# A change to a kernel

A Trainium2 kernel in raw Bass. Each change is traced through the code before it is run; then its result is given, and at the end why.

## The inputs

From the reference program:

~~~python
kernel_name = 'mk_decoder_postln_d2_seqx_r8_8bd1a4'
~~~

The reference program's inputs, by name, type and shape:

~~~text
x: float32 [2, 512, 128]
ctx_1024: float32 [2, 77, 128]
L0_attn_w_attn: float32 [384, 128]
L0_attn_b_attn: float32 [384]
L0_attn_w_proj: float32 [128, 128]
L0_attn_b_proj: float32 [128]
L0_xattn_Wq: float32 [128, 128]
L0_xattn_Wk: float32 [128, 128]
L0_xattn_Wv: float32 [128, 128]
L0_xattn_Wo: float32 [128, 128]
L0_xattn_lambda_param: float32 []
L0_xattn_ln1_g: float32 [128]
L0_xattn_ln1_b: float32 [128]
L0_xattn_ln2_g: float32 [128]
L0_xattn_ln2_b: float32 [128]
L0_xattn_ffn_w1: float32 [128, 512]
L0_xattn_ffn_b1: float32 [512]
L0_xattn_ffn_w2: float32 [512, 128]
L0_xattn_ffn_b2: float32 [128]
L0_ffn_Wr: float32 [128, 8]
L0_ffn_br: float32 [8]
L0_ffn_W1: float32 [8, 128, 128]
L0_ffn_b1: float32 [8, 128]
L0_ffn_W2: float32 [8, 128, 128]
L0_ffn_b2: float32 [8, 128]
L1_attn_time_decay: float32 [128]
L1_attn_time_first: float32 [128]
L1_attn_time_mix_k: float32 [1, 1, 128]
L1_attn_time_mix_v: float32 [1, 1, 128]
L1_attn_time_mix_r: float32 [1, 1, 128]
L1_attn_Wk: float32 [128, 128]
L1_attn_Wv: float32 [128, 128]
L1_attn_Wr: float32 [128, 128]
L1_attn_Wo: float32 [128, 128]
L1_xattn_Wq: float32 [128, 128]
L1_xattn_bq: float32 [128]
L1_xattn_Wk: float32 [128, 128]
L1_xattn_bk: float32 [128]
L1_xattn_Wv: float32 [128, 128]
L1_xattn_bv: float32 [128]
L1_xattn_Wo: float32 [128, 128]
L1_xattn_bo: float32 [128]
L1_ffn_w1_w: float32 [512, 128]
L1_ffn_w1_s: float32 [512]
L1_ffn_w2_w: float32 [512, 128]
L1_ffn_w2_s: float32 [512]
L1_ffn_h1_w: float32 [512, 512]
L1_ffn_h1_s: float32 [512]
L1_ffn_h2_w: float32 [512, 512]
L1_ffn_h2_s: float32 [512]
L1_ffn_w3_w: float32 [128, 512]
L1_ffn_w3_s: float32 [128]
~~~

## The kernel

This version passes the check below. Parts that the changes do not touch are left out, as marked.

~~~python
from contextlib import ExitStack
import concourse.bass as bass
from concourse import mybir
F32 = mybir.dt.float32
BF16 = mybir.dt.bfloat16
U32 = mybir.dt.uint32
ALU = mybir.AluOpType
ACT = mybir.ActivationFunctionType
AX = mybir.AxisListType
P = 128
NB = 2
T = 512
TT = T // P
NKEY = 77
NE = 8
TOPK = 2
NF = 4
EPS = 1e-5
VW = 32
H0, D0 = 16, 8
HX = (8, 16)
# ... lines 22 to 24 left out
NS = len(QPART)
# ... lines 26 to 28 left out
G = 4
NG0 = H0 // G
FIRST = {"q": 1, "val": 1, "split": 3, "stack": 16 * NS, "msc": TT * HX[0] // G, "mx": TT * HX[0] // G, "mt": 1,
# ... lines 32 to 39 stand in the diff
EXP_UNITS = [[(h, 0, 0)] for h in range(G)] + [[(h, 3, 0), (h, 1, 128)] for h in range(G)] \
    + [[(0, 2, 0), (1, 2, 256)], [(2, 2, 0), (3, 2, 256)]]
NX = len(EXP_UNITS)
DIAGONALS = [(T, 1)] * G + [(P, 2)] * G + [(256, 2)] * 2
# ... lines 44 to 49 stand in the diff
        items += [(n + j / NM, "max", n, j) for j in range(NM)]
# ... lines 51 to 65 stand in the diff
    def cross(L):
        groups = HX[L] // G
        out = [((f"cross_query{L}",), 11.0)]
        out += [((f"cross_max{L}", i, g), 0.5) for i in range(TT) for g in range(groups)]
        out += [((f"cross_rowmax{L}",), 7.0)]
        for g in range(groups + 1):
            if g < groups:
                out += [((f"cross_score{L}", G * g + k), 0.6) for k in (0, 1)]
            if g:
                out.append(((f"cross_values{L}", g - 1), 0.8))
            if g < groups:
                out += [((f"cross_score{L}", G * g + k), 0.6) for k in (2, 3)]
            if g:
                out += [((f"cross_den{L}", g - 1), 0.4), ((f"cross_div{L}", g - 1), 0.4)]
        return out + [((f"cross_out{L}",), 4.0)]
# ... lines 81 to 95 stand in the diff
        def sb(name, shape, dt=F32):
            return ctx.enter_context(nc.sbuf_tensor(name, shape, dt))
        def sem(name):
            return ctx.enter_context(nc.semaphore(name))
        def sems(name):
            return [sem(f"{name}_{b}") for b in range(NB)]
        w = {}
        for name, (shape, _) in LOADS.items():
# ... lines 104 to 106 left out
        center, mean, ident = (w["const"][:, P * i:P * (i + 1)] for i in range(3))
# ... lines 108 to 110 left out
        col = {name: w["cols"][:, i:i + n] for name, i, n in COLS}
# ... lines 112 to 114 left out
        qe = pair("qe", [P, T])
# ... lines 116 to 119 left out
        kstack = pair("kstack", [P, H0, T], BF16)
        work = pair("work", [P, 1792])
# ... lines 122 to 124 left out
        v0 = sb("v0", [P, NB, TT, H0, VW])
        probs = sb("probs", [P, NPROB, T])
        mx = pair("mx", [P, TT * H0])
        mt = pair("mt", [64, 2, P])
        mp = pair("mp", [64, 3, P], BF16)
        wmix = [sb(f"wmix{i}", [P, 2, P]) for i in range(3)]
        omm = sb("omm", [P, 3])
# ... lines 132 to 138 left out
        wh = [v0[:, i, :, :, :].rearrange("p a h c -> p (a h c)").rearrange("p (k n) -> p k n", k=NF)
              for i in range(2)]
        qx = [kstack[b][:, 0:8, :] for b in range(NB)]
# ... lines 142 to 147 stand in the diff
            parts = area[:, 2 * n:2 * n + 3 * n // 2].bitcast(BF16).rearrange("p (i t) -> p i t", i=3)
            return area[:, 0:n], area[:, n:2 * n], parts
        q_split = [split_tiles(work[b], T) for b in range(NB)]
        k_split = [split_tiles(wide[b], T) for b in range(NB)]
        kx_split = [(z[L][:, 0:NB * NKEY], z[L][:, NB * NKEY:2 * NB * NKEY],
                     qe[L][:, 0:3 * NB * NKEY // 2].bitcast(BF16).rearrange("p (i t) -> p i t", i=3))
                    for L in range(2)]
        psum = ctx.enter_context(nc.psum_tensor("psum", [P, 8, 512], F32))
        def bank(i):
# ... lines 157 to 164 stand in the diff
        s_load = {name: sem("load_" + name) for name in LOAD_GROUPS}
        def loaded(engine, name):
            group = next(g for g, names in LOAD_GROUPS.items() if name in names)
            n = len(LOAD_GROUPS[group]) if group != "x" else NB
            engine.wait_ge(s_load[group], 16 * n)
# ... lines 170 to 178 left out
        s_kx_val = sem("kx_value")
# ... lines 180 to 183 left out
        s_wmix = sem("wmix")
        s_small = sem("small")
        s_param = sem("param")
# ... lines 187 to 193 left out
        s_exp = sem("exp_done")
        s_mask = sem("masked")
        s_pv = sem("values_done")
        s_den = sem("denominators")
        s_rec = sem("reciprocal")
        s_div = sem("divided")
        s_proj = sems("projected")
        s_wh = sem("load_wh")
        s_z, s_cent, s_sq, s_var, s_rstd, s_aff, s_x = (
            sems(n) for n in ("residual", "centered", "squared", "variance", "rstd", "gained", "state"))
# ... lines 204 to 212 left out
                              "expert_gelu", "expert_down"))
        s_rk, s_rcp, s_rscan, s_rpool, s_rexp, s_rout = (
            sems(n) for n in ("mix_proj", "mix_copied", "mix_dve", "mix_pool", "mix_exp", "mix_out"))
# ... lines 216 to 226 stand in the diff
            def load(name):
                group = next(g for g, names in LOAD_GROUPS.items() if name in names)
                sp.dma_start(w[name][:], dram[name]).then_inc(s_load[group], 16)
            for name in ("x", "qk", "cols", "const"):
                if name == "x":
                    for b in range(NB):
                        sp.dma_start(state(b), dram["x"][:, T * b:T * (b + 1)]).then_inc(s_load["x"], 16)
# ... lines 234 to 238 left out
            def stack(dst, parts, which, d, done, split, n, value, m):
                for part in range(3):
                    if part == 0:
                        sp.wait_ge(value, m)
                    else:
                        sp.wait_ge(split, n + part + 1)
                    for s in range(NS):
                        if which[s] == part:
                            sp.dma_start(dst[d * s:d * (s + 1)], parts[:, part, :]).then_inc(done, 16)
            for u in range(2 * NB):
                b, is_key = u // 2, u % 2
                if u % 2 == 0:
                    sp.wait_ge(s_vzero, b + 1)
                else:
                    sp.wait_ge(s_zero, 8 * b + 1)
                if is_key:
# ... lines 255 to 277 stand in the diff
                              x_split[b], L * FIRST["split"], x_val[b], L + 1)
                    if step == f"cross_rowmax{L}":
                        q = qx[b] if L == 0 else qstack[b]
                        for i in range(3):
                            if i == 0:
                                sp.wait_ge(x_mval[b], L + 1)
# ... lines 284 to 290 stand in the diff
            sp.wait_ge(s_store, 16 * NB)
        @block.tensor
        def _(pe):
            loaded(pe, "x")
# ... lines 295 to 300 left out
            for L in range(2):
                pe.matmul(psum[:, 6, 256 * L:256 * L + NB * NKEY], w["xkv"][:, 2 * P * L:2 * P * L + P],
                          w["ctx"][:, :], start=True, stop=True, skip_group_check=True).then_inc(s_kx, 1)
            for b in range(NB):
                pe.wait_ge(s_qk_val, b + 1)
                for k in range(TT):
                    o = psum[:, b, P * k:P * (k + 1)]
                    pe.matmul(o, state(b)[:, P * k:P * (k + 1)], w["v0"][:, 0:P], start=True, stop=False)
                    mm = pe.matmul(o, ones, w["v0"][0:1, P:2 * P], start=False, stop=True)
                mm.then_inc(s_v0, 1)
            pe.wait_ge(s_qk_val, 3)
            for L in range(2):
                for b in range(NB):
                    o = psum[0:NKEY, 2, P * (2 * L + b):P * (2 * L + b + 1)]
                    pe.matmul(o, w["ctx"][:, NKEY * b:NKEY * (b + 1)], w["xkv"][:, 2 * P * L + P:2 * P * (L + 1)],
                              start=True, stop=L == 0)
                    if L == 1:
# ... lines 318 to 335 stand in the diff
                        pe.wait_ge(s_stack[2 * b], 16 * NS)
                        pe.wait_ge(s_stack[2 * b + 1], 16 * NS)
                        pe.wait_ge(s_zero, 7 * b + 3)
                    o = turn(kind, n, j)
                    width = P * (i + 1)
                    for k in range(nh):
# ... lines 342 to 344 left out
                        mm = pe.matmul(o[:, width * (k + 1) - P:width * (k + 1)], ident_b[:, :], mask_b[:, :],
                                       start=False, stop=True, skip_group_check=True)
                    mm.then_inc(s_msc, 1)
                if kind == "rowmax":
                    o = turn(kind, n)
                    pe.wait_ge(s_mx, NM * (n + 1))
                    pe.transpose(o[0:G * TT, 0:P], mx[n % 2][:, 0:G * TT], ident).then_inc(s_mt, 1)
                if kind == "score":
# ... lines 353 to 367 stand in the diff
                if kind in VALUE_UNITS:
# ... lines 369 to 386 stand in the diff
                    o = turn(kind, n)
                    for k in range(NG0):
# ... lines 389 to 395 stand in the diff
                if step.startswith("norm_var"):
                    pe.wait_ge(s_sq[b], int(step[-1]) + 1)
                    pe.matmul(own(b, 1), mean, sq[b][:, :], start=True, stop=True).then_inc(s_var[b], 1)
                for L in range(2):
# ... lines 400 to 405 left out
                    if step == f"cross_max{L}":
                        i, g = at
                        u = i * (HX[L] // G) + g
                        if u == 0:
                            pe.wait_ge(x_stack[b], L * FIRST["stack"] + 16 * NS)
                            pe.wait_ge(s_kx_stack, 2 * 16 * NS)
                        if u >= 4:
                            pe.wait_ge(x_mx[b], L * FIRST["mx"] + u - 3)
                        for k in range(G):
                            h = G * g + k
                            mm = pe.matmul(own(b, u % 4)[:, NKEY * k:NKEY * (k + 1)], q[:, h, P * i:P * (i + 1)],
                                           kx[L][:, h, NKEY * b:NKEY * (b + 1)], start=True, stop=True)
                        mm.then_inc(x_msc[b], 1)
# ... lines 419 to 425 stand in the diff
                            pe.wait_ge(x_maug[b], L * FIRST["maug"] + 48)
                        if h >= 2:
                            pe.wait_ge(x_exp[b], L * FIRST["exp"] + h - 1)
                        pe.matmul(own(b, h % 2)[0:NKEY, :], kx[L][:, h, NKEY * b:NKEY * (b + 1)], q[:, h, :],
                                  start=True, stop=True).then_inc(x_sc[b], 1)
                    if step == f"cross_values{L}":
                        g, = at
                        pe.wait_ge(x_exp[b], L * FIRST["exp"] + G * (g + 1))
                        if g >= 2:
                            pe.wait_ge(x_div[b], L * FIRST["div"] + g - 1)
# ... lines 436 to 442 stand in the diff
                        ng = HX[L] // G
                        loaded(pe, "xo")
                        pe.wait_ge(x_div[b], L * FIRST["div"] + ng)
                        for k in range(ng):
                            c = P * (2 * L + k)
                            mm = pe.matmul(own(b, 0), w["xo"][:, c:c + P], w4[b][:, k, :],
                                           start=k == 0, stop=k == ng - 1)
                        mm.then_inc(x_out[b], 1)
# ... lines 451 to 456 left out
                if step == "ffn_down":
                    for j in range(NF):
                        pe.wait_ge(s_relu[b], max(j + 1, 1))
                        mm = pe.matmul(own(b, 0), w["ffn"][:, P * (NF + j):P * (NF + j + 1)], w4[b][:, j, :],
# ... lines 461 to 472 left out
                if step == "expert_down":
                    for k in range(TOPK):
                        pe.wait_ge(s_egelu[b], k + 1)
                        mm = pe.matmul(own(b, 2), work[b][:, MOE * k + P:MOE * k + 2 * P], w4[b][:, k, :],
                                       start=k == 0, stop=k == TOPK - 1)
                    mm.then_inc(s_edown[b], 1)
                if step == "mix_in":
                    pe.wait_ge(s_wmix, 6)
# ... lines 481 to 485 left out
                if step == "mix_out":
                    pe.wait_ge(s_rscan[b], MIX_DVE)
                    pe.matmul(own(b, 3), w["mix"][:, 3 * P:4 * P], scratch[b][:, 7, :],
                              start=True, stop=True).then_inc(s_rout[b], 1)
# ... lines 490 to 514 stand in the diff
                    for k in range(NF):
                        mm = pe.matmul(own(b, 0), w["gate"][:, P * (2 * NF + k):P * (2 * NF + k + 1)],
                                       w4[b][:, k, :], start=k == 0, stop=k == NF - 1)
                    mm.then_inc(s_dn[b], 1)
        @block.scalar
        def _(act):
            def value_and_first(src, dst, first, bias, scale=1.0):
                if bias is None:
                    act.activation(dst, src, ACT.Copy, scale=scale)
                    return act.activation(first, src, ACT.Copy, scale=scale)
                act.activation(dst, src, ACT.Identity, bias=bias)
                return act.activation(first, src, ACT.Identity, bias=bias)
            def reciprocal(tile, chain, done):
                act.activation(tile, tile, ACT.Ln).then_inc(chain, 1)
# ... lines 529 to 531 left out
            def tables(name):
                if held[0] != name:
                    act.preload_act_table_set(name)
                    held[0] = name
            tables(LN_EXP)
            loaded(act, "cols")
            act.activation(decay[:, 0:1], col["decay"], ACT.Exp).then_inc(s_small, 1)
            act.activation(keep[:, 0:1], col["lambda"], ACT.Exp, scale=-1.0).then_inc(s_small, 1)
            for u in range(2 * NB):
                act.wait_ge(s_qk, u + 1)
                value, _, parts = (q_split, k_split)[u % 2][u // 2]
                value_and_first(bank(u), value, parts[:, 0, :], col["bq" if u % 2 == 0 else "bk"]) \
                    .then_inc(s_qk_val, 1)
            for L in range(2):
                act.wait_ge(s_kx, 2)
# ... lines 547 to 559 stand in the diff
                    v = NX * n + j
# ... lines 561 to 572 stand in the diff
                if step.startswith(("norm_var", "mix_scan", "mix_divide", "cross_score", "cross_den")):
                    tables(LN_EXP)
                if step.startswith("norm_var"):
# ... lines 576 to 581 left out
                    act.activation(rstd[b][:, :], rstd[b][:, :], ACT.Exp, scale=-0.5).then_inc(s_rstd[b], 1)
                for L in range(2):
                    if step == f"cross_query{L}":
                        act.wait_ge(x_q[b], L * FIRST["q"] + 1)
                        value, _, parts = q_split[b]
                        value_and_first(own(b, 0), value, parts[:, 0, :], None if L == 0 else col["xbq"]) \
                            .then_inc(x_val[b], 1)
# ... lines 589 to 602 stand in the diff
                        act.wait_ge(x_den[b], L * FIRST["den"] + g + 1)
                        reciprocal(den_tile(b, g), x_rec[b], 2 * (L * FIRST["den"] + g))
                if step == "ffn_up":
                    for j in range(NF):
# ... lines 607 to 609 left out
                if step == "expert_up":
                    tables("gelu_and_others")
                    for k in range(TOPK):
                        act.wait_ge(s_eup[b], k + 1)
                        act.activation(w4[b][:, k, :], own(b, k), ACT.Gelu,
                                       bias=work[b][:, MOE * k + 2 * P:MOE * k + 2 * P + 1]).then_inc(s_egelu[b], 1)
# ... lines 616 to 624 left out
                if step == "mix_scan":
                    s = scratch[b]
                    act.wait_ge(s_rscan[b], 5)
                    act.activation(s[:, 2:4, :], s[:, 2:4, :], ACT.Exp).then_inc(s_rexp[b], 1)
                    act.wait_ge(s_rpool[b], 1)
                    act.wait_ge(s_rscan[b], 6)
                    act.activation(s[:, 4:6, :], s[:, 4:6, :], ACT.Exp).then_inc(s_rexp[b], 1)
                if step == "mix_divide":
                    s = scratch[b]
                    act.wait_ge(s_rscan[b], 11)
# ... lines 635 to 653 stand in the diff
                dve.tensor_tensor(rest, value, parts[:, 0, :], ALU.subtract).then_inc(chain, 1)
                dve.wait_ge(chain, done + 1)
                dve.tensor_copy(parts[:, 1, :], rest).then_inc(chain, 1)
                dve.wait_ge(chain, done + 2)
                dve.tensor_tensor(parts[:, 2, :], rest, parts[:, 1, :], ALU.subtract).then_inc(chain, 1)
# ... lines 659 to 670 left out
            for b in range(NB):
                dve.wait_ge(s_v0, b + 1)
                dve.tensor_copy(v0[:, b, :, :, 0:D0].rearrange("p k h d -> p (k h) d"),
                                bank(b).rearrange("p (k d) -> p k d", d=D0)).then_inc(s_v0_out, 1)
            dve.wait_ge(s_small, 2)
            dve.tensor_scalar(keep[:, 1:2], keep[:, 0:1], 1.0, None, ALU.add).then_inc(s_param, 1)
            dve.wait_ge(s_param, 1)
            dve.reciprocal(keep[:, 0:1], keep[:, 1:2]).then_inc(s_param, 1)
            dve.wait_ge(s_param, 2)
            dve.tensor_scalar(keep[:, 2:3], keep[:, 0:1], -1.0, 1.0, ALU.mult, ALU.add).then_inc(s_param, 1)
            dve.tensor_scalar(decay[:, 1:2], decay[:, 0:1], -1.0, None, ALU.mult).then_inc(s_param, 1)
# ... lines 682 to 689 stand in the diff
                        for L in range(2):
                            dve.wait_ge(s_kx_val, L + 1)
                            split_rest(*kx_split[L], s_kx_split, 3 * L)
                        dve.wait_ge(s_vx, 1)
                        dve.wait_ge(s_zero, 12)
                        for L in range(2):
                            for c in range(NB):
                                o = psum[0:NKEY, 2, P * (2 * L + c):P * (2 * L + c + 1)]
                                dve.tensor_copy(vx[L][:, c, :, 0:DX[L]], o.rearrange("p (h d) -> p h d", d=DX[L])) \
                                    .then_inc(s_vx_out, 1)
                    if n >= 2 and j == 0:
# ... lines 701 to 707 stand in the diff
                    dve.wait_ge(s_mval, n + 1)
                    split_rest(mt[n % 2][0:G * TT, 0, :], mt[n % 2][0:G * TT, 1, :], mp[n % 2][0:G * TT],
# ... lines 710 to 726 stand in the diff
                    if n in (1, 2):
                        dst = qe[b] if n == 1 else z[b]
                        dve.scalar_tensor_tensor(out=dst[:, :], in0=own(b, 0), scalar=col[f"ln{n}_g"],
# ... lines 730 to 739 left out
                    else:
                        dve.tensor_tensor(state(b), own(b, 0), rstd[b][:, :], ALU.mult).then_inc(s_x[b], 1)
                for L in range(2):
                    if step == f"cross_query{L}":
                        dve.wait_ge(x_val[b], L * FIRST["val"] + 1)
                        split_rest(*q_split[b], x_split[b], L * FIRST["split"])
                    if step == f"cross_max{L}":
                        i, g = at
# ... lines 748 to 759 stand in the diff
                        dve.stream_shuffle(den_tile(b, g), own(b, 2 + g % 2), [DX[L]] * VW).then_inc(x_den[b], 1)
                    if step == f"cross_div{L}":
                        g, = at
                        dve.wait_ge(x_rec[b], 2 * (L * FIRST["den"] + g + 1))
                        if L == 0:
                            dve.scalar_tensor_tensor(out=w4[b][:, g, :], in0=own(b, 2 + g % 2),
                                                     scalar=keep[:, 2:3], in1=den_tile(b, g),
                                                     op0=ALU.mult, op1=ALU.mult).then_inc(x_div[b], 1)
# ... lines 768 to 770 left out
                    if step == f"cross_out{L}":
                        dve.wait_ge(x_out[b], L * FIRST["out"] + 1)
# ... lines 773 to 814 left out
                if step == "mix_scan":
# ... lines 816 to 833 left out
                    dve.tensor_tensor(s[:, 0, :], s[:, 0, :], s[:, 6, :], ALU.mult).then_inc(s_rscan[b], 1)
                if step == "mix_divide":
# ... lines 836 to 838 left out
                    dve.tensor_tensor(s[:, 7, :], s[:, 0, :], s[:, 2, :], ALU.mult).then_inc(s_rscan[b], 1)
                if step == "mix_out":
# ... lines 841 to 852 stand in the diff
                                             op0=ALU.mult, op1=ALU.add).then_inc(s_z[b], 1)
        @block.gpsimd
        def _(pool):
            def fill(stack, first, end, value):
                return pool.memset(stack[first:end, :, :].rearrange("p h t -> p (h t)").bitcast(F32), value)
            fill(kstack[0], 32, 64, ONES).then_inc(s_zero, 1)
            pool.wait_ge(s_zero, 1)
            fill(kstack[0], 64, P, 0.0).then_inc(s_zero, 1)
# ... lines 861 to 865 left out
            pool.memset(v0[:, :, :, :, :].rearrange("p b k h c -> p (b k h c)"), 0.0).then_inc(s_zero, 1)
# ... lines 867 to 875 left out
            fill(kstack[1], 32, 64, ONES).then_inc(s_zero, 1)
            pool.wait_ge(s_zero, 9)
            fill(kstack[1], 64, P, 0.0).then_inc(s_zero, 1)
# ... lines 879 to 882 left out
            pool.wait_ge(s_zero, 11)
            for L in range(2):
# ... lines 885 to 906 stand in the diff
                        e = pool.value_load(choice[b][0:1, k:k + 1], min_val=0, max_val=NE - 1)
                        pool.tensor_copy(work[b][:, MOE * k:MOE * (k + 1)],
                                         w["moe"][:, bass.ds(e * MOE, MOE)]).then_inc(s_pick[b], 1)
# ... lines 910 to 916 left out
                    pool.tensor_scalar(qe[b][:, :], state(b), b2s[b][:, 1:2], None, ALU.add).then_inc(s_b2s[b], 1)
# ... lines 918 to 932 left out
MOE = 2 * P + 2
# ... lines 934 to 953 left out
def laid_out(i):
# ... lines 955 to 992 left out
    mix = np.stack([i[f"L1_attn_time_mix_{k}"].reshape(P) for k in "kvr"], 1)
# ... lines 994 to 1009 left out
def kernel(**inputs):
# ... lines 1011 to 1014 left out
    arrays, dram = {}, {}
    for name, a in laid_out(inputs).items():
        a = np.ascontiguousarray(a)
        arrays[f"in_{name}"] = a
        dram[name] = nc.dram_tensor(f"in_{name}", a.shape, mybir.dt.from_np(a.dtype), kind="ExternalInput").ap()
# ... lines 1020 to 1023 left out
~~~

## The check

Each version is built for the chip and then run in the instruction-level simulator with its race detector on. The run must end, and the outputs must be finite and agree with the reference within bounds. A version can fail by a data race, a semaphore race, a deadlock, NaN or inf, wrong values, a read of memory that it has not written, or a refusal by the build. The simulator fills memory that was never written with NaN and refuses most reads of bytes that still belong to an earlier tile. The race detector takes semaphore waits and drains, with what follows from them, as order. Queue order serves between TensorE's matmuls and transposes, except in the row-tile case below; on another engine it does not order a compute instruction's write after an earlier compute instruction's read, whatever the distance. It also counts as data races, when nothing orders them, two engines on one PSUM bank and 32-partition quadrant, reads included; two matmuls from different row tiles of one tiling mode into one bank and quadrant; and two Pool instructions in which different Q7 cores both read or both write the same 16 partitions, the cores being counted from each operand's start partition. A wait on an engine's compute instruction covers its earlier compute instructions. Most reads of SBUF or PSUM bytes last written under another tensor's name are refused, padding included.

## Change 1, to the kernel above

~~~diff
--- before.py
+++ after.py
@@ -32,8 +32,9 @@
          "mval": 1, "msplit": 3, "maug": 48, "sc": HX[0], "exp": HX[0], "pv": HX[0] // G,
          "den": HX[0] // G, "div": HX[0] // G, "out": 1}
 LN_EXP = "natural_log_exp_and_others"
-RING_BANKS = (4, 5)
-OFFSET = 0.3
+SCORE_BANKS = ((0, 1, 2, 6), (5, 6))
+RING_BANKS = ((4, 5), (4,))
+OUT_BANKS = ((3, 7), (7, 7))
 NEG = -1e38
 MAX_UNITS = [(0, 0, 4), (1, 0, 2), (1, 2, 2)] + [(i, h, 1) for i in (2, 3) for h in range(G)]
 NM = len(MAX_UNITS)
@@ -44,6 +45,8 @@
 VALUE_UNITS = {"values0": range(0, 4), "values1": range(4, 8), "values2": range(8, 10)}
 NPROB = 8
 LAG = 1.95
+PACE = (13.0, 17.0)
+CAUSAL = ("max", "rowmax", "score", "values0", "values1", "values2", "denominator", "divide", "project")
 def causal_items():
     items = []
     for n in range(NB * NG0):
@@ -51,15 +54,18 @@
         items.append((n + 1 + 1.5 / NM, "rowmax", n, 0))
         parts = [("score", n, 0), ("score", n, 1), ("values1", n - 1, 0), ("score", n, 2), ("score", n, 3),
                  ("values2", n - 1, 0), ("score", n, 4), ("denominator", n - 1, 0), ("score", n, 5),
-                 ("score", n, 6), ("values0", n, 0), ("score", n, 7), ("divide", n - 1, 0), ("score", n, 8),
+                 ("score", n, 6), ("divide", n - 1, 0), ("values0", n, 0), ("score", n, 7), ("score", n, 8),
                  ("score", n, 9)]
         items += [(n + LAG + k / len(parts), *part) for k, part in enumerate(parts) if part[1] >= 0]
     last = NB * NG0 - 1
     items += [(last + LAG + 1, "values1", last, 0), (last + LAG + 1.05, "values2", last, 0)]
     items += [(last + LAG + 1.1, "denominator", last, 0), (last + LAG + 1.12, "divide", last, 0)]
     for b in range(NB):
-        items.append((NG0 * (b + 1) + LAG + 0.95 + 0.3 * (b == 1), "project", b, 0))
-    return [i[1:] for i in sorted(items, key=lambda i: i[0])]
+        items.append((PROJECT[b], "project", b, 0))
+    return [(us(at), *i) for at, *i in sorted(items, key=lambda i: i[0])]
+PROJECT = (NG0 + LAG + 0.95, 2 * NG0 + LAG + 1.25)
+def us(groups):
+    return PACE[0] * min(groups, PROJECT[0]) + PACE[1] * max(0, groups - PROJECT[0])
 def later_steps():
     def norm(n):
         return [((f"norm_mean{n}",), 2.0), ((f"norm_var{n}",), 3.2)]
@@ -81,15 +87,20 @@
     chain = norm(0) + cross(0) + norm(1) + [(("ffn_up",), 3.5), (("ffn_down",), 4.5)] + norm(2) + norm(3)
     chain += [(("route",), 3.5), (("expert_up",), 3.0), (("expert_down",), 3.0)] + norm(4)
     chain += [(("mix_in",), 7.0), (("mix_scan",), 7.0), (("mix_divide",), 2.0), (("mix_out",), 2.0)] + norm(5)
-    chain += cross(1) + norm(6) + [(("gate",), 8.0), (("hidden1",), 15.0), (("hidden2",), 15.0), (("down",), 4.5)]
-    chain += norm(7)
+    chain += cross(1) + norm(6) + [((step, j), 1.8) for step in ("gate",) for j in range(NF)]
+    chain += [((step, j, k), 0.86) for step in ("hidden1", "hidden2") for j in range(NF) for k in range(NF)]
+    chain += [(("down",), 4.5)] + norm(7)
     timed = []
     for b in range(NB):
-        at = OFFSET * b
+        at = us(PROJECT[b]) + 1.5
         for (step, *args), takes in chain:
             timed.append((at, b, (step, b, *args)))
             at += takes
-    return [step for _, _, step in sorted(timed, key=lambda x: x[:2])]
+    return timed
+def order():
+    parts = [(at, 0, (kind, n, j, "", n // NG0 if kind != "project" else n, ())) for at, kind, n, j in causal_items()]
+    parts += [(at, 1, ("", 0, 0, step, b, tuple(args))) for at, b, (step, _, *args) in later_steps()]
+    return [part for _, _, part in sorted(parts, key=lambda p: p[:2])]
 def decoder(nc, dram, out):
     ctx = ExitStack()
     with ctx:
@@ -142,6 +153,9 @@
         scratch = [kstack[b][:, :, :].rearrange("p h t -> p (h t)").bitcast(F32).rearrange("p (j t) -> p j t", t=T)
                    for b in range(NB)]
         w4 = [wide[b][:, :].rearrange("p (j t) -> p j t", t=T) for b in range(NB)]
+        xmx = [qe[b][:, 0:64] for b in range(NB)]
+        xmt = [qe[b][0:64, 64:320].rearrange("p (i t) -> p i t", i=2) for b in range(NB)]
+        xmp = [qe[b][0:64, 320:512].bitcast(BF16).rearrange("p (i t) -> p i t", i=3) for b in range(NB)]
         def state(b):
             return xs[b][:, 1:T + 1]
         def split_tiles(area, n):
@@ -157,8 +171,10 @@
             return psum[:, i, :]
         def den_tile(b, g):
             return (rstd, sq)[g % 2][b][:, :]
-        def cross_probs(b, h):
-            at = probs[:, G * b + h % G, :] if h % (2 * G) < G else scratch[b][:, G + h % G, :]
+        def cross_probs(L, b, h):
+            free = [scratch[b][:, G + i, :] for i in range(G)] + [w4[b][:, 2, :], w4[b][:, 3, :]] \
+                + [work[b][:, 0:T], work[b][:, T:2 * T]]
+            at = free[h] if L == 0 else scratch[b][:, h % (2 * G), :]
             return at[0:NKEY, :]
         def own(b, i):
             return psum[:, 4 * b + i, :]
@@ -216,11 +232,18 @@
         s_ga, s_gs, s_gb, s_gh, s_h1, s_g1, s_h2, s_g2, s_dn = (
             sems(n) for n in ("gate_a", "gate_silu", "gate_b", "gated", "hid1", "gelu1", "hid2", "gelu2", "down"))
         s_store = sem("stored")
-        items = causal_items()
-        ring = [i for i in items if i[0] in ("max", "rowmax", "project")]
-        def ring_bank(kind, n, j=0):
-            return bank(RING_BANKS[ring.index((kind, n, j)) % len(RING_BANKS)])
-        steps = later_steps()
+        course = order()
+        users = {i: [] for i in range(8)}
+        ring = [part[0:3] for part in course if part[0] in ("max", "rowmax", "project")]
+        for kind, n, j, _, b, _ in course:
+            if kind == "score":
+                users[SCORE_BANKS[b][(NX * n + j) % len(SCORE_BANKS[b])]].append((kind, n, j))
+            if (kind, n, j) in ring:
+                users[RING_BANKS[b][ring.index((kind, n, j)) % len(RING_BANKS[b])]].append((kind, n, j))
+        def item_bank(kind, n, j=0):
+            return bank(next(i for i in users if (kind, n, j) in users[i]))
+        def out_bank(n):
+            return OUT_BANKS[n // NG0][n % 2]
         block = ctx.enter_context(nc.Block())
         @block.sync
         def _(sp):
@@ -255,23 +278,23 @@
                     stack(kstack[b], k_split[b][2], KPART, D0, s_stack[u], s_qk_split, 3 * u, s_qk_val, u + 1)
                 else:
                     stack(qstack[b], q_split[b][2], QPART, D0, s_stack[u], s_qk_split, 3 * u, s_qk_val, u + 1)
-            for kind, n, _ in items:
+            for kind, n, j, step, b, at in course:
                 if kind == "rowmax":
                     if n == 1:
                         for L in range(2):
                             sp.wait_ge(s_zero, 8)
                             stack(kx[L], kx_split[L][2], KPART, DX[L], s_kx_stack, s_kx_split, 3 * L, s_kx_val,
                                   L + 1)
-                    b, g = n // NG0, n % NG0
+                    g = n % NG0
                     sp.wait_ge(s_msplit, 3 * (n + 1))
                     for i in range(3):
                         dst = qstack[b][AUG0 + i:AUG0 + i + 1, G * g:G * (g + 1), :]
                         sp.dma_start(dst, mp[n % 2][0:G * TT, i, :]) \
                             .then_inc(s_maug, 16)
-            sp.wait_ge(s_pv, NX * NB * NG0)
-            for i in range(2):
-                sp.dma_start(wh[i], dram[f"h{i + 1}"]).then_inc(s_wh, 16)
-            for step, b, *_ in steps:
+                if step == "cross_query0" and b == 1:
+                    sp.wait_ge(s_pv, NX * NB * NG0)
+                    for i in range(2):
+                        sp.dma_start(wh[i], dram[f"h{i + 1}"]).then_inc(s_wh, 16)
                 for L in range(2):
                     if step == f"cross_query{L}":
                         stack(qx[b] if L == 0 else qstack[b], q_split[b][2], QPART, DX[L], x_stack[b],
@@ -284,7 +307,7 @@
                             else:
                                 sp.wait_ge(x_msplit[b], L * FIRST["msplit"] + i + 1)
                             dst = q[AUGX[L] + i:AUGX[L] + i + 1, :, :]
-                            sp.dma_start(dst, mp[b][0:HX[L] * TT, i, :]).then_inc(x_maug[b], 16)
+                            sp.dma_start(dst, xmp[b][0:HX[L] * TT, i, :]).then_inc(x_maug[b], 16)
                 if step == "norm_var7":
                     sp.wait_ge(s_x[b], 7)
                     sp.dma_start(out[:, T * b:T * (b + 1)], state(b)).then_inc(s_store, 16)
@@ -318,18 +341,21 @@
                         mm = pe.matmul(o, ones[:, 0:NKEY], w["xbv"][0:1, :], start=False, stop=True)
             mm.then_inc(s_vx, 1)
             def turn(kind, n, j=0):
-                at = ring.index((kind, n, j))
-                if at >= len(RING_BANKS):
-                    kind, n, j = ring[at - len(RING_BANKS)]
+                i = next(i for i in users if (kind, n, j) in users[i])
+                at = users[i].index((kind, n, j))
+                if at > 0:
+                    kind, n, j = users[i][at - 1]
                     if kind == "max":
                         pe.wait_ge(s_mx, NM * n + j + 1)
                     if kind == "rowmax":
                         pe.wait_ge(s_mval, n + 1)
+                    if kind == "score":
+                        pe.wait_ge(s_exp, NX * n + j + 1)
                     if kind == "project":
                         pe.wait_ge(s_z[n], 1)
-                return bank(RING_BANKS[at % len(RING_BANKS)])
-            for kind, n, j in items:
-                b, g = n // NG0, n % NG0
+                return bank(i)
+            for kind, n, j, step, b, at in course:
+                g = n % NG0
                 if kind == "max":
                     i, h0, nh = MAX_UNITS[j]
                     if g == 0 and j == 0:
@@ -353,15 +379,15 @@
                     v = NX * n + j
                     if j == 0:
                         pe.wait_ge(s_maug, 48 * (n + 1))
-                    if v >= 4:
-                        pe.wait_ge(s_exp, v - 3)
-                    else:
+                    o = turn(kind, n, j)
+                    if v < len(SCORE_BANKS[0]):
+                        pe.wait_ge(s_kx_val, 2)
                         pe.wait_ge(s_qk_val, 4)
                         pe.wait_ge(s_v0_out, 2)
                         pe.wait_ge(s_vx_out, 4)
                     for h, k, c in EXP_UNITS[j]:
                         width = T - P * k
-                        mm = pe.matmul(bank(v % 4)[:, c:c + width], kstack[b][:, G * g + h, P * k:P * (k + 1)],
+                        mm = pe.matmul(o[:, c:c + width], kstack[b][:, G * g + h, P * k:P * (k + 1)],
                                        qstack[b][:, G * g + h, P * k:T], start=True, stop=True,
                                        skip_group_check=True)
                     mm.then_inc(s_sc, 1)
@@ -369,18 +395,15 @@
                     units = VALUE_UNITS[kind]
                     pe.wait_ge(s_mask, NX * n + units[-1] + 1)
                     if units[0] == 0 and n >= 2:
-                        pe.wait_ge(s_div, n - 1)
-                    if n == 0 and units[0] == 0:
-                        pe.wait_ge(s_kx_val, 2)
+                        pe.wait_ge(s_div, n - 1 if n < NG0 else n)
                     blocks = [(k, h, u, c) for u in units for h, k, c in EXP_UNITS[u]]
                     for k, h, u, c in sorted(blocks):
                         width = T - P * k
-                        mm = pe.matmul(psum[VW * h:VW * (h + 1), 6 + n % 2, P * k:T], v0[:, b, k, G * g + h, :],
+                        mm = pe.matmul(psum[VW * h:VW * (h + 1), out_bank(n), P * k:T], v0[:, b, k, G * g + h, :],
                                        probs[:, (NX * n + u) % NPROB, c:c + width], start=k == 0, stop=k == 2,
                                        skip_group_check=True, tile_position=(0, VW * h))
                     mm.then_inc(s_pv, len(units))
                 if kind == "project":
-                    b = n
                     if b == 0:
                         loaded(pe, "o0")
                     pe.wait_ge(s_div, NG0 * (b + 1))
@@ -389,7 +412,6 @@
                         mm = pe.matmul(o, w["o0"][:, P * k:P * (k + 1)], w4[b][:, k, :],
                                        start=k == 0, stop=k == NG0 - 1)
                     mm.then_inc(s_proj[b], 1)
-            for step, b, *at in steps:
                 if step.startswith("norm_mean"):
                     pe.wait_ge(s_z[b], int(step[-1]) + 1)
                     pe.matmul(own(b, 0), center, z[b][:, :], start=True, stop=True).then_inc(s_cent[b], 1)
@@ -419,7 +441,7 @@
                     if step == f"cross_rowmax{L}":
                         n = TT * HX[L]
                         pe.wait_ge(x_mx[b], L * FIRST["mx"] + TT * HX[L] // G)
-                        pe.transpose(own(b, 2)[0:n, 0:P], mx[b][:, 0:n], ident).then_inc(x_mt[b], 1)
+                        pe.transpose(own(b, 2)[0:n, 0:P], xmx[b][:, 0:n], ident).then_inc(x_mt[b], 1)
                     if step == f"cross_score{L}":
                         h, = at
                         if h == 0:
@@ -436,7 +458,7 @@
                         for k in range(G):
                             h = G * g + k
                             mm = pe.matmul(own(b, 2 + g % 2)[VW * k:VW * (k + 1), :], vx[L][:, b, h, :],
-                                           cross_probs(b, h), start=True, stop=True, skip_group_check=True,
+                                           cross_probs(L, b, h), start=True, stop=True, skip_group_check=True,
                                            tile_position=(0, VW * k))
                         mm.then_inc(x_pv[b], 1)
                     if step == f"cross_out{L}":
@@ -490,25 +512,24 @@
                 if step == "gate":
                     loaded(pe, "gate")
                     pe.wait_ge(s_x[b], 6)
-                    for j in range(NF):
-                        if j >= 2:
-                            pe.wait_ge(s_gs[b], j - 1)
-                        pe.matmul(own(b, 2 * j % 4), w["gate"][:, P * j:P * (j + 1)], state(b),
-                                  start=True, stop=True).then_inc(s_ga[b], 1)
-                        if j >= 2:
-                            pe.wait_ge(s_gh[b], j - 1)
-                        pe.matmul(own(b, (2 * j + 1) % 4), w["gate"][:, P * (NF + j):P * (NF + j + 1)], state(b),
-                                  start=True, stop=True).then_inc(s_gb[b], 1)
-                for i, (name, src, ready, done, free) in enumerate((
-                        ("hidden1", 0, s_gh, s_h1, s_gh), ("hidden2", 4, s_g1, s_h2, s_g1))):
+                    j, = at
+                    if j >= 2:
+                        pe.wait_ge(s_gs[b], j - 1)
+                    pe.matmul(own(b, 2 * j % 4), w["gate"][:, P * j:P * (j + 1)], state(b),
+                              start=True, stop=True).then_inc(s_ga[b], 1)
+                    if j >= 2:
+                        pe.wait_ge(s_gh[b], j - 1)
+                    pe.matmul(own(b, (2 * j + 1) % 4), w["gate"][:, P * (NF + j):P * (NF + j + 1)], state(b),
+                              start=True, stop=True).then_inc(s_gb[b], 1)
+                for i, (name, src, ready, done) in enumerate((("hidden1", 0, s_gh, s_h1), ("hidden2", 4, s_g1, s_h2))):
                     if step == name:
-                        pe.wait_ge(s_wh, 32)
-                        for j in range(NF):
-                            if j == 0:
-                                pe.wait_ge(ready[b], NF)
-                            for k in range(NF):
-                                mm = pe.matmul(own(b, j), wh[i][:, k, P * j:P * (j + 1)],
-                                               scratch[b][:, src + k, :], start=k == 0, stop=k == NF - 1)
+                        j, k = at
+                        if j == k == 0:
+                            pe.wait_ge(s_wh, 32)
+                            pe.wait_ge(ready[b], NF)
+                        mm = pe.matmul(own(b, j), wh[i][:, k, P * j:P * (j + 1)], scratch[b][:, src + k, :],
+                                       start=k == 0, stop=k == NF - 1)
+                        if k == NF - 1:
                             mm.then_inc(done[b], 1)
                 if step == "down":
                     pe.wait_ge(s_g2[b], NF)
@@ -547,13 +568,12 @@
                 value, _, parts = kx_split[L]
                 value_and_first(psum[:, 6, 256 * L:256 * L + NB * NKEY], value, parts[:, 0, :],
                                 None if L == 0 else col["xbk"]).then_inc(s_kx_val, 1)
-            for kind, n, j in items:
-                b = n // NG0
+            for kind, n, j, step, b, at in course:
                 if kind == "rowmax":
                     act.wait_ge(s_mt, n + 1)
                     if n >= 2:
                         act.wait_ge(s_maug, 48 * (n - 1))
-                    o = ring_bank(kind, n)[0:G * TT, 0:P]
+                    o = item_bank(kind, n)[0:G * TT, 0:P]
                     value_and_first(o, mt[n % 2][0:G * TT, 0, :], mp[n % 2][0:G * TT, 0, :], None, -1.0) \
                         .then_inc(s_mval, 1)
                 if kind == "score":
@@ -561,12 +581,13 @@
                     act.wait_ge(s_sc, v + 1)
                     if v >= NPROB:
                         act.wait_ge(s_pv, v - NPROB + 1)
-                    act.activation(probs[:, v % NPROB, :], bank(v % 4), ACT.Exp, scale=float(D0) ** -0.5) \
+                    tables(LN_EXP)
+                    act.activation(probs[:, v % NPROB, :], item_bank(kind, n, j), ACT.Exp, scale=float(D0) ** -0.5) \
                         .then_inc(s_exp, 1)
                 if kind == "denominator":
                     act.wait_ge(s_den, n + 1)
+                    tables(LN_EXP)
                     reciprocal(den_tile(b, n), s_rec, 2 * n)
-            for step, b, *at in steps:
                 if step.startswith("norm_mean"):
                     act.wait_ge(s_cent[b], int(step[-1]) + 1)
                     act.activation(sq[b][:, :], own(b, 0), ACT.Square).then_inc(s_sq[b], 1)
@@ -589,14 +610,14 @@
                     if step == f"cross_rowmax{L}":
                         n = TT * HX[L]
                         act.wait_ge(x_mt[b], L * FIRST["mt"] + 1)
-                        value_and_first(own(b, 2)[0:n, 0:P], mt[b][0:n, 0, :], mp[b][0:n, 0, :], None, -1.0) \
+                        value_and_first(own(b, 2)[0:n, 0:P], xmt[b][0:n, 0, :], xmp[b][0:n, 0, :], None, -1.0) \
                             .then_inc(x_mval[b], 1)
                     if step == f"cross_score{L}":
                         h, = at
                         act.wait_ge(x_sc[b], L * FIRST["sc"] + h + 1)
                         if h >= 2 * G:
                             act.wait_ge(x_pv[b], L * FIRST["pv"] + h // G - 1)
-                        act.activation(cross_probs(b, h), own(b, h % 2)[0:NKEY, :], ACT.Exp,
+                        act.activation(cross_probs(L, b, h), own(b, h % 2)[0:NKEY, :], ACT.Exp,
                                        scale=float(DX[L]) ** -0.5).then_inc(x_exp[b], 1)
                     if step == f"cross_den{L}":
                         g, = at
@@ -635,19 +656,19 @@
                     reciprocal(s[:, 2, :], s_rexp[b], 2)
                 if step == "gate":
                     tables("silu_and_others")
-                    for j in range(NF):
-                        act.wait_ge(s_ga[b], j + 1)
-                        act.activation(w4[b][:, j, :], own(b, 2 * j % 4), ACT.Silu,
-                                       scale=col["w1_s"][:, j:j + 1]).then_inc(s_gs[b], 1)
+                    j, = at
+                    act.wait_ge(s_ga[b], j + 1)
+                    act.activation(w4[b][:, j, :], own(b, 2 * j % 4), ACT.Silu,
+                                   scale=col["w1_s"][:, j:j + 1]).then_inc(s_gs[b], 1)
                 for name, dst, ready, scale, done in (
                         ("hidden1", [scratch[b][:, 4 + j, :] for j in range(NF)], s_h1, "h1_s", s_g1),
                         ("hidden2", [w4[b][:, j, :] for j in range(NF)], s_h2, "h2_s", s_g2)):
-                    if step == name:
+                    if step == name and at[1] == NF - 1:
                         tables("gelu_and_others")
-                        for j in range(NF):
-                            act.wait_ge(ready[b], j + 1)
-                            act.activation(dst[j], own(b, j), ACT.Gelu, scale=col[scale][:, j:j + 1]) \
-                                .then_inc(done[b], 1)
+                        j = at[0]
+                        act.wait_ge(ready[b], j + 1)
+                        act.activation(dst[j], own(b, j), ACT.Gelu, scale=col[scale][:, j:j + 1]) \
+                            .then_inc(done[b], 1)
         @block.vector
         def _(dve):
             def split_rest(value, rest, parts, chain, done):
@@ -682,8 +703,8 @@
             dve.tensor_scalar(omm[:, :], col["mix"], -1.0, 1.0, ALU.mult, ALU.add).then_inc(s_param, 1)
             for b in range(NB):
                 dve.memset(xs[b][:, 0:1], 0.0).then_inc(s_param, 1)
-            for kind, n, j in items:
-                b, g = n // NG0, n % NG0
+            for kind, n, j, step, b, at in course:
+                g = n % NG0
                 if kind == "max":
                     i, h0, nh = MAX_UNITS[j]
                     if n == 1 and j == 0:
@@ -701,7 +722,7 @@
                         dve.wait_ge(s_mt, n - 1)
                     dve.wait_ge(s_msc, NM * n + j + 1)
                     width = P * (i + 1)
-                    src = ring_bank(kind, n, j)[:, 0:nh * width].rearrange("p (h k) -> p h k", h=nh)
+                    src = item_bank(kind, n, j)[:, 0:nh * width].rearrange("p (h k) -> p h k", h=nh)
                     dve.tensor_reduce(mx[n % 2][:, TT * h0 + i:TT * (h0 + nh - 1) + i + 1:TT], src, AX.X, ALU.max) \
                         .then_inc(s_mx, 1)
                 if kind == "rowmax":
@@ -710,17 +731,15 @@
                                s_msplit, 3 * n)
                 if kind == "denominator":
                     dve.wait_ge(s_pv, NX * (n + 1))
-                    dve.stream_shuffle(den_tile(b, n), bank(6 + n % 2), [D0] * VW).then_inc(s_den, 1)
+                    dve.stream_shuffle(den_tile(b, n), bank(out_bank(n)), [D0] * VW).then_inc(s_den, 1)
                 if kind == "divide":
                     dve.wait_ge(s_rec, 2 * (n + 1))
-                    dve.tensor_tensor(w4[b][:, g, :], bank(6 + n % 2), den_tile(b, n), ALU.mult) \
+                    dve.tensor_tensor(w4[b][:, g, :], bank(out_bank(n)), den_tile(b, n), ALU.mult) \
                         .then_inc(s_div, 1)
                 if kind == "project":
-                    b = n
                     dve.wait_ge(s_proj[b], 1)
-                    dve.scalar_tensor_tensor(out=z[b][:, :], in0=ring_bank(kind, n), scalar=col["bo"], in1=state(b),
+                    dve.scalar_tensor_tensor(out=z[b][:, :], in0=item_bank(kind, n), scalar=col["bo"], in1=state(b),
                                              op0=ALU.add, op1=ALU.add).then_inc(s_z[b], 1)
-            for step, b, *at in steps:
                 if step.startswith("norm_var"):
                     n = int(step[-1])
                     dve.wait_ge(s_rstd[b], n + 1)
@@ -748,12 +767,12 @@
                         u = i * (HX[L] // G) + g
                         dve.wait_ge(x_msc[b], L * FIRST["msc"] + u + 1)
                         src = own(b, u % 4)[:, 0:G * NKEY].rearrange("p (h k) -> p h k", h=G)
-                        dve.tensor_reduce(mx[b][:, TT * G * g + i:TT * (G * (g + 1) - 1) + i + 1:TT], src, AX.X, ALU.max) \
+                        dve.tensor_reduce(xmx[b][:, TT * G * g + i:TT * (G * (g + 1) - 1) + i + 1:TT], src, AX.X, ALU.max) \
                             .then_inc(x_mx[b], 1)
                     if step == f"cross_rowmax{L}":
                         n = TT * HX[L]
                         dve.wait_ge(x_mval[b], L * FIRST["mval"] + 1)
-                        split_rest(mt[b][0:n, 0, :], mt[b][0:n, 1, :], mp[b][0:n], x_msplit[b], L * FIRST["msplit"])
+                        split_rest(xmt[b][0:n, 0, :], xmt[b][0:n, 1, :], xmp[b][0:n], x_msplit[b], L * FIRST["msplit"])
                     if step == f"cross_den{L}":
                         g, = at
                         dve.wait_ge(x_pv[b], L * FIRST["pv"] + g + 1)
@@ -841,12 +860,12 @@
                     dve.wait_ge(s_rout[b], 1)
                     dve.tensor_tensor(z[b][:, :], own(b, 3), state(b), ALU.add).then_inc(s_z[b], 1)
                 if step == "gate":
-                    for j in range(NF):
-                        dve.wait_ge(s_gb[b], j + 1)
-                        dve.wait_ge(s_gs[b], j + 1)
-                        dve.scalar_tensor_tensor(out=scratch[b][:, j, :], in0=own(b, (2 * j + 1) % 4),
-                                                 scalar=col["w2_s"][:, j:j + 1], in1=w4[b][:, j, :],
-                                                 op0=ALU.mult, op1=ALU.mult).then_inc(s_gh[b], 1)
+                    j, = at
+                    dve.wait_ge(s_gb[b], j + 1)
+                    dve.wait_ge(s_gs[b], j + 1)
+                    dve.scalar_tensor_tensor(out=scratch[b][:, j, :], in0=own(b, (2 * j + 1) % 4),
+                                             scalar=col["w2_s"][:, j:j + 1], in1=w4[b][:, j, :],
+                                             op0=ALU.mult, op1=ALU.mult).then_inc(s_gh[b], 1)
                 if step == "down":
                     dve.wait_ge(s_dn[b], 1)
                     dve.scalar_tensor_tensor(out=z[b][:, :], in0=own(b, 0), scalar=col["w3_s"], in1=state(b),
@@ -885,22 +904,24 @@
                 last = pool.memset(vx[L][:, :, :, DX[L]:DX[L] + 1], 1.0)
             last.then_inc(s_zero, 1)
             pool.wait_ge(s_zero, 12)
-            for kind, n, j in items:
+            for kind, n, j, step, b, at in course:
                 if kind == "score":
                     v = NX * n + j
                     pool.wait_ge(s_exp, v + 1)
-                    step, m = DIAGONALS[j]
-                    view = probs[:, v % NPROB, 0:step * m].rearrange("p (m s) -> p m s", s=step)[:, :, 0:P]
+                    apart, m = DIAGONALS[j]
+                    view = probs[:, v % NPROB, 0:apart * m].rearrange("p (m s) -> p m s", s=apart)[:, :, 0:P]
                     pool.affine_select(out=view, in_=view, compare_op=ALU.is_ge, fill=0.0, base=0,
                                        pattern=[[0, m], [1, P]], channel_multiplier=-1).then_inc(s_mask, 1)
-            loaded(pool, "mix")
-            pool.wait_ge(s_param, 5)
-            for i in range(3):
-                wi = w["mix"][:, P * i:P * (i + 1)]
-                pool.tensor_scalar(wmix[i][:, 0, :], wi, col["mix"][:, i:i + 1], None, ALU.mult).then_inc(s_wmix, 1)
-                pool.tensor_scalar(wmix[i][:, 1, :], wi, omm[:, i:i + 1], None, ALU.mult).then_inc(s_wmix, 1)
-            loaded(pool, "moe")
-            for step, b, *at in steps:
+                if step == "norm_mean0" and b == 0:
+                    loaded(pool, "mix")
+                    loaded(pool, "moe")
+                    pool.wait_ge(s_param, 5)
+                    for i in range(3):
+                        wi = w["mix"][:, P * i:P * (i + 1)]
+                        pool.tensor_scalar(wmix[i][:, 0, :], wi, col["mix"][:, i:i + 1], None, ALU.mult) \
+                            .then_inc(s_wmix, 1)
+                        pool.tensor_scalar(wmix[i][:, 1, :], wi, omm[:, i:i + 1], None, ALU.mult) \
+                            .then_inc(s_wmix, 1)
                 if step == "route":
                     pool.wait_ge(s_choice[b], 1)
                     for k in range(TOPK):
~~~

### Trace

1. Hunks in order.
   - Constants: `SCORE_BANKS`, `RING_BANKS` and `OUT_BANKS` become per batch.
   - `causal_items`: "divide" moves ahead of "values0"; times go through `us`.
   - `later_steps`: gate and hidden split into sub-steps; batch start is `us(PROJECT[b]) + 1.5`. New `order()` merges both lists.
   - `xmx`, `xmt`, `xmp` are views of `qe[b]`; `cross_probs(L, b, h)` uses scratch, w4 and work instead of `probs`.
   - `users`, `item_bank`, `out_bank` and `turn` form per-bank chains.
   - SP: one loop; wh loads at `cross_query0`, b == 1.
   - PE: chained score banks, new `s_div` wait, split gate and hidden.
   - ACT: added `tables(LN_EXP)`, split steps.
   - DVE: new banks, `xmx`.
   - Pool: one loop; wmix at `norm_mean0`, b == 0.

2. Python shape. Causal parts are `(kind, n, j, "", b, ())`, later ones `("", 0, 0, step, b, args)`. `("",0,0)` is not in `ring`, and `"".startswith("norm_var")` is false. `at[1]` is evaluated only after `step == name`. Pool's `step, m = DIAGONALS[j]` would have clobbered `step`; it is now `apart, m`. `us` strictly increases, so causal order is kept.

3. Times. NG0 = 4, so PROJECT = (6.9, 11.2). us(6.9) = 89.7, so batch 0 starts at 91.2; us(11.2) = 162.8, so batch 1 starts at 164.3. Last values2 is at 10.0, about 142.4. Batch 0 therefore overlaps groups 4 to 7 of batch 1.

4. Ring bank of project 0. Ring entries before 6.9: 66 maxima of n = 0..5, 10 of n = 6 (10/11 = 0.909 is later) and 6 rowmaxes, 82 in all. 82 % 2 = 0 gives bank 4. Could batch 1's next max overwrite it before DVE reads it? The next user of bank 4 finds the project as predecessor and runs `pe.wait_ge(s_z[n], 1)`. Closed.

5. Batch 0 score banks. v = 0 takes bank 0, v = 3 bank 6, v = 4 bank 0 with `s_exp` >= 1. At v = 0 PE has waited `s_kx_val` 2 (bank 6), `s_qk_val` 4 (banks 0 to 3), `s_v0_out` 2 and `s_vx_out` 4. Values of n = 0 now go to bank 3, used before by the fourth projection; that same wait on 4 precedes them on PE.

6. Batch 1 score banks. v = 40 takes bank 5, whose predecessor is a batch 0 ring item, read before `s_mx` or `s_mval`. v = 41 takes bank 6 after v = 39 (39 % 4 = 3, bank 6), wait `s_exp` >= 40. v = 79 takes bank 6 after v = 77, wait 78. Each wait targets the immediate prior user, so every reader is covered.

7. Output banks: 3, 7, 3, 7, then 7 always. n = 2 waits `s_div` 1 (n = 0 divided), n = 3 waits 2, n = 4 waits 4 (n = 3 used bank 7), n = 7 waits 7. Can the wait hang? values0 of n sits after "divide" n-1 in the parts, "denominator" is at index 7 and values2 at 5, so every producer comes earlier. Accumulation: `start=k == 0` opens each quadrant in values0, and no other matmul touches bank 3 or 7 before values2; by the Trainium skill's PSUM page a start clears only its bank and quadrants.

8. `probs` slots. Exp v waits `s_pv` v - 7. At n+1: j = 1 needs 10n+4 (values0 n), j = 2 needs 10n+5 (values1, index 2, before score 2), j = 6 needs 10n+9 (values2, index 5), j = 8 needs 10(n+1)+1 (values0, index 11, before score 8). No cycle, even with two score banks.

9. Banks across batches. Batch 0 later steps use 0 to 3; batch 1 causal work uses 4 (ring), 5 and 6 (scores), 7 (outputs). Batch 0's first write waits `s_z[0]`, after `s_proj`, after `s_div` 4, which implies all masks and exps of n <= 3. Batch 1's `own` is 4 to 7, behind `s_z[1]` and `s_div` 8.

10. `xmx`, `xmt`, `xmp`. Columns 0:64, 64:320 (2*128) and 320:512 (192 fp32 = 384 bf16 = 3*128) are disjoint. Is `qe[L]` still being read by the kx stack DMAs? cross_max u == 0 has `pe.wait_ge(s_kx_stack, 2 * 16 * NS)`, and DVE's `xmx` write waits `x_msc` from PE. For L = 1, earlier readers of `qe` in the printed flow end before the `s_z` that the norm needs. The transpose reads 32 or 64 columns, all reduced first by TT*HX/G units. The later norm write of `qe` follows `x_maug`, which PE waited.

11. `cross_probs` L = 0. h = 0..3 use scratch 4..7, while `qx` is heads 0:8 of kstack, scratch 0..3: disjoint. h = 4, 5 use w4 slots 2, 3; cross_div writes slots 0, 1 only, and the project's reads are behind `s_z`. h = 6, 7 use work 0:1024, the value and rest of `q_split`. Has DVE finished reading them? `stack` waits split n + 3 before its last part, PE waits `x_stack`, ACT waits `x_sc`. Only rows 0:77 are written and read. Eight slots, no reuse.

12. `cross_probs` L = 1: scratch h % 8, q in qstack. h = 8 waits `x_pv` 2 + 1, which frees slots 0..3; h = 12 waits one more. Mix readers of scratch end before `s_rscan` MIX_DVE and `s_z`.

13. Shared mx, mt, mp and probs are now left to causal work in all printed lines. `den_tile` is per batch. A shuffle at n rewrites the tile read by divide n-2; values0 of n waited for that division.

14. wh overlays all of v0. SP waits `s_pv` 80 before the loads. Could PE block first at hidden1 of batch 0? Chain time to hidden1 is 5.2+34+5.2+8+10.4+9.5+5.2+18+5.2+46+5.2+7.2 = 159.1, so 250.3; the load step is at 169.5 and the last values at 142.4. No cycle.

15. `s_maug` sharing. DMAs of n+1 need transpose n+1 at n+2.136, and PE's wait 48*(n+1) is at n+1.95, so no later increment can meet the earlier wait.

16. Split gate and hidden. gate j waits `s_gs`, `s_gh` j-1, from earlier sub-steps. hidden1 (0,0) waits `s_gh` 4, hidden2 waits `s_g1` 4, so all four banks are read before reuse. Groups stay open across the other batch's matmuls, but in other banks. ACT acts only at k == 3.

17. Tables. Scores and denominators now call `tables(LN_EXP)`, gate and hidden call theirs per sub-step, and norm_var, mix_scan, mix_divide, cross_score and cross_den are in the list. The ACT lines 616 to 624 are left out and stay undecided; nothing printed contradicts them.

18. Pool. wmix is written before route and mix; `s_wmix` 6 guards PE. The load issues (lines 234 to 238) are left out, but SP's printed position for them is before the course. The operands start at the same partition.

19. Weighing. Every engine walks one course, and each wait found points to an earlier or the same item. The riskiest new access is values0 of n = 4 on bank 7, closed by `pe.wait_ge(s_div, n - 1 if n < NG0 else n)`; next is `qe` reuse, closed by the `s_kx_stack` wait. No fault was found; the forecast is that the version passes, the residue lying in lines left out.

Verdict before the run: it passes the check (chance of passing: 85 in 100).

### Result

The version passed the check.

## Why change 1 passed

A near version deadlocked:

~~~text
DeadlockException: Deadlock detected!
simulate(): machine quiescent with 76 timeline(s) still parked — deadlock:
  core 0 I-110: parked on SemWait { wait: SyncWait { sync_type: semaphore, id: 132, ant_name: Some("rowmax_split"), wait_mode: sem_ge_imm, wait_value: Some(3), wait_reg: None }, receive_overhead_ns: 0 }
  core 0 I-1746: parked on SemWait { wait: SyncWait { sync_type: semaphore, id: 130, ant_name: Some("rowmax_turned"), wait_mode: sem_ge_imm, wait_value: Some(1), wait_reg: None }, receive_overhead_ns: 8 }
[cut]
~~~

From that version to this one:

~~~diff
--- before.py
+++ after.py
@@ -234,13 +234,11 @@
         s_store = sem("stored")
         course = order()
-        users = {}
+        users = {i: [] for i in range(8)}
+        ring = [part[0:3] for part in course if part[0] in ("max", "rowmax", "project")]
         for kind, n, j, _, b, _ in course:
             if kind == "score":
-                banks = SCORE_BANKS[b]
-                users.setdefault(banks[(NX * n + j) % len(banks)], []).append((kind, n, j))
-        ring = [part[0:3] for part in course if part[0] in ("max", "rowmax", "project")]
-        for at, (kind, n, j) in enumerate(ring):
-            banks = RING_BANKS[(n if kind == "project" else n // NG0)]
-            users.setdefault(banks[at % len(banks)], []).append((kind, n, j))
+                users[SCORE_BANKS[b][(NX * n + j) % len(SCORE_BANKS[b])]].append((kind, n, j))
+            if (kind, n, j) in ring:
+                users[RING_BANKS[b][ring.index((kind, n, j)) % len(RING_BANKS[b])]].append((kind, n, j))
         def item_bank(kind, n, j=0):
             return bank(next(i for i in users if (kind, n, j) in users[i]))
@@ -911,6 +909,6 @@
                     v = NX * n + j
                     pool.wait_ge(s_exp, v + 1)
-                    step, m = DIAGONALS[j]
-                    view = probs[:, v % NPROB, 0:step * m].rearrange("p (m s) -> p m s", s=step)[:, :, 0:P]
+                    apart, m = DIAGONALS[j]
+                    view = probs[:, v % NPROB, 0:apart * m].rearrange("p (m s) -> p m s", s=apart)[:, :, 0:P]
                     pool.affine_select(out=view, in_=view, compare_op=ALU.is_ge, fill=0.0, base=0,
                                        pattern=[[0, m], [1, P]], channel_multiplier=-1).then_inc(s_mask, 1)
~~~

The riskiest spot is bank 5, which changes role. `RING_BANKS = ((4, 5), (4,))` gives it to batch 0's maxima and rowmaxes, and `SCORE_BANKS = ((0, 1, 2, 6), (5, 6))` gives it to batch 1's even scores. `turn` waits on `users[i][at - 1]`, so each list must stand in PE issue order. The passing code fills `users` for both kinds inside the single loop `for kind, n, j, _, b, _ in course:`. That is the order PE walks, so each predecessor is already issued, and its reader stands at that same earlier item in the reading engine's walk. Score v = 40 then follows a batch 0 ring item.

The near version appended every score first and the ring items afterwards. `users[5]` began with v = 40, 42, ..., 78, which is 20 entries. Ring item 1, `("max", 0, 1)`, came next and took v = 78 as predecessor, so PE waited for `s_exp` >= 79. Those scores stand later in PE's own queue, so nothing could raise it.

The message shows only waits for `rowmax_turned` 1 and `rowmax_split` 3. Both follow from group 0's maxima never finishing. The PE wait itself is not among the lines shown; it follows from the printed `turn` and the order of the lists. The rule comes from the code: an in-order engine must not wait on work queued behind that wait. The `step` to `apart` rename changes no semaphore in the printed lines.

The trace in hindsight. The forecast was right. Steps 4 to 6 decided it: they named the immediate prior user of banks 4, 5 and 6, with project 0 at ring index 82 and v = 40 after a batch 0 ring item, and all recount correctly. They took the lists to be in issue order without quoting the loop over `course` that makes them so. Step 19 ranked bank 7 and `qe` reuse as the riskiest, not bank 5's handover.

Step 17 left ACT's table state open over left-out lines, and step 18 rested on left-out load issues. Step 10 relied on printed flow only for layer 1's `qe`. The pass settles these for the simulator; a chip was not run.

To carry over. When a bank moves from one kind of work to another and waits come from a per-bank list of users, check that the list is built in the engine's issue order across all kinds. Work out the predecessor of the first item of each kind on the shared bank.
